# A change to a kernel

A Trainium2 kernel in raw Bass for eight cores. Each change is traced through the code before it is run; then its result is given, and at the end why.

## The inputs

From the reference program:

~~~python
kernel_name = 'mk_sandwich_d1_jaxref_r8_811da1'
~~~

The reference program's inputs, by name, type and shape, before any split over the cores:

~~~text
L0_attn_x: float32 [4, 1024, 128]
L0_attn_w_attn: float32 [384, 128]
L0_attn_b_attn: float32 [384]
L0_attn_w_proj: float32 [128, 128]
L0_attn_b_proj: float32 [128]
L0_attn_w_assign: float32 [64, 128]
L0_ffn_ln1_g: float32 [128]
L0_ffn_ln1_b: float32 [128]
L0_ffn_w_qkv: float32 [128, 384]
L0_ffn_b_qkv: float32 [384]
L0_ffn_w_o: float32 [128, 128]
L0_ffn_b_o: float32 [128]
L0_ffn_ln2_g: float32 [128]
L0_ffn_ln2_b: float32 [128]
L0_ffn_gate_w: float32 [128, 8]
L0_ffn_gate_b: float32 [8]
L0_ffn_W1: float32 [8, 128, 512]
L0_ffn_b1: float32 [8, 512]
L0_ffn_W2: float32 [8, 512, 128]
L0_ffn_b2: float32 [8, 128]
~~~

## The kernel

This version passes the check below. Parts that the changes do not touch are left out, as marked.

~~~python
import struct
from typing import Callable
from dataclasses import dataclass
import concourse.bass as bass
from concourse import mybir
from contextlib import ExitStack
P = 128
B, T, C = 4, 1024, 128
CORES = 8
OWN = B * T // CORES
H, D = 16, 8
HG, J = 4, 4
NT, NOWN = T // P, OWN // P
NCL, GS = 64, 32
NTPC = T // NCL
NCPG = GS // NTPC
NG = T // GS
E, DFF = 8, 512
FC = DFF // P
TK = T + NCL
PARTS = 3
# ... lines 22 to 28 stand in the diff
HW = 32
SCALE = float(D) ** -0.5
EPS = 1e-5
NEG = -1e30
TWO_ONES = struct.unpack("f", struct.pack("I", 0x3F803F80))[0]
fp32 = mybir.dt.float32
bf16 = mybir.dt.bfloat16
ALU = mybir.AluOpType
ACT = mybir.ActivationFunctionType
AX = mybir.AxisListType
def over(ap, n, axis=1):
    a = ap.unsqueeze(axis)
    s = list(a.shape)
    s[axis] = n
    return a.broadcast_to(s)
class Chain:
    def __init__(self, eng, sem):
        self.eng, self.sem, self.n = eng, sem, 0
    def __call__(self, ins):
        self.n += 1
        ins.then_inc(self.sem, 1)
        self.eng.wait_ge(self.sem, self.n)
class Buffers:
    pass
def program(nc, A, out):
    ctx = ExitStack()
    v = Buffers()
    with ctx:
        def sb(name, shape, dt=fp32):
            return ctx.enter_context(nc.sbuf_tensor(name, shape, dt))
        v.sem = lambda name: ctx.enter_context(nc.semaphore(name))
        dram = lambda name, shape: nc.dram_tensor(name, shape, bf16, kind="Internal").ap()
        v.q1_dram, v.k1_dram = (dram(f"{n}_parts1", [2, PARTS, D, H, 512]) for n in "qk")
        v.c1_dram = dram("c_parts1", [PARTS, D, H, NCL])
        v.q2_dram, v.k2_dram = (dram(f"{n}_parts2", [H * D, len(PAIRS), w]) for n, w in (("q", OWN), ("k", T)))
# ... lines 64 to 68 left out
        v.hT = sb("hT", [P, T])
        v.Qst = sb("Qst", [P, 2, HG, J, 512], bf16)
        v.Kst = sb("Kst", [P, HG, J, TK], bf16)
        v.K2 = v.Qst[:, 0, :, :, :].rearrange("p g j n -> p g (j n)").rearrange("p g (j n) -> p g j n", j=2)
        v.Q2 = sb("Q2", [P, HG, 2 * OWN], bf16)
        v.Vst = sb("Vst", [P, NT, H, HW])
        v.Vcl = sb("Vcl", [P, H // 2, 2 * HW])
        work = sb("work", [P, 2 * (T + TK) + PARTS * (T + TK) // 2])
# ... lines 77 to 80 left out
        v.QF, v.QR, v.KF, v.KR = (carve(w) for w in (T, T, TK, TK))
        v.Qp = carve(PARTS * T // 2).bitcast(bf16).rearrange("p (a n) -> p a n", a=PARTS)
        v.Kp = carve(PARTS * TK // 2).bitcast(bf16).rearrange("p (a n) -> p a n", a=PARTS)
# ... lines 84 to 86 left out
        v.rec = carve(4 * J)
# ... lines 88 to 90 left out
        v.bprow, v.borow = sb("bprow", [P, C]), sb("borow", [P, C])
        v.W1, v.W2 = sb("W1", [P, E, DFF]), sb("W2", [P, E, FC, C])
        v.b1T = sb("b1T", [P, E, FC])
        v.b2b = sb("b2b", [P, E, C])
        v.gw, v.gbrow, v.iota = sb("gw", [P, E]), sb("gbrow", [P, E]), sb("iota", [P, E])
        tabs = sb("tabs", [P, TABS])
        place[0] = 0
        def table(n):
            place[0] += n
            return tabs[:, place[0] - n:place[0]]
        v.tabs = tabs
        v.cols, v.qtab, v.ktab, v.ctab, v.ind = (table(n) for n in (8, GS, 2 * KSPAN, NCL, NOCT))
        (v.BQ1, v.BK1, v.BQ2, v.BK2, v.G1, v.B1, v.G2, v.B2) = range(8)
        v.bvrow = sb("bvrow", [P, 2, C])
        v.eps = sb("eps", [P, 1])
        v.stat, v.mv = sb("stat", [P, NT, 6]), sb("mv", [P, NT, 2])
        v.small, v.shift1 = sb("small", [P, 8, NT]), sb("shift1", [P, NT])
        v.lg, v.wt = sb("lg", [P, NT]), sb("wt", [P, NT])
        v.sm, v.wT, v.sm2 = sb("sm", [NT, P]), sb("wT", [NT, P]), sb("sm2", [NT, 2, E])
        v.Aw, v.cxT = sb("Aw", [P, NCL]), sb("cxT", [P, P])
        v.Mneg, v.Mres = ([sb(f"{n}{i}", [P, J * 4]) for i in range(2)] for n in ("Mneg", "Mres"))
        v.Mhalf = [sb(f"Mhalf{i}", [P, 2, J * 4]) for i in range(2)]
        v.Mpart = [sb(f"Mpart{i}", [P, PARTS * J * 4], bf16) for i in range(2)]
        v.MT = [sb(f"MT{i}", [PARTS * J * 4, P], bf16) for i in range(2)]
        v.was = sb("was", [P, NT, C])
        v.Y = v.was
        v.GL, v.red = sb("GL", [P, 6, NOWN, E]), sb("red", [P, 7, NOWN])
# ... lines 118 to 125 stand in the diff
        v.parts_ready = {(n, a): v.sem(f"{n}_part{a}_ready") for n in "qk" for a in range(PARTS)}
        v.kc_ready = v.sem("cluster_parts_ready")
        v.stored2 = v.sem("parts2_stored")
        v.stacked2 = [v.sem(f"stack2_{g}_loaded") for g in range(HG)]
        stages = [prepare1(A, v), attend1(A, v), prepare2(v), attend2(A, v), route(v), experts(v, out)]
        with nc.Block() as block:
            @block.sync
            def _(sp):
                for stage in stages:
                    stage.sync(sp)
            @block.scalar
            def _(act):
                for stage in stages:
                    stage.scalar(act)
            @block.gpsimd
            def _(pool):
                for stage in stages:
                    stage.gpsimd(pool)
            @block.vector
            def _(dve):
                for stage in stages:
                    stage.vector(dve)
            @block.tensor
            def _(pe):
                for stage in stages:
                    stage.tensor(pe)
@dataclass
# ... lines 153 to 158 left out
def nothing(eng):
    pass
def row_stats(dve, chain, v, src, n):
    for t in range(n):
        last = dve.bn_stats(v.stat[:, t, :], src(t))
    chain(last)
    for t in range(n):
        last = dve.bn_aggr(v.mv[:, t, :], v.stat[:, t, :])
    return last
def bank(v, i, n=2):
    return v.ps[:, i:i + n, :].rearrange("p a n -> p (a n)")
def sliding(ap, at, n, step, width):
    a = ap[:, at:at + width]
    return bass.AP(a.tensor, a.offset, [a.ap[0], [step, n], [1, width]])
def prepare1(A, v):
    S = {n: v.sem(f"p1_{n}") for n in (
        "x0", "x1", "ident", "w1", "was", "tabs", "bv", "const", "chain", "aggr", "root", "norm", "turned", "hT",
        "q_ps", "k_ps", "v_ps", "lg", "lgT", "shifted", "ex", "wT", "wback", "aw", "cx_ps", "cx", "ck",
        "qf", "kf", "qr", "kr", "kc", "values")}
    qm, km = A["c_qrows"].bitcast(bf16), A["c_krows"].bitcast(bf16)
    cols = lambda n: slice(n * 512, n * 512 + 512)
    KC = v.KF[:, T:TK]
    ready = v.parts_ready
    grouped = lambda ap: ap.rearrange("p (g s) -> p g s", s=GS)
    flat = lambda ap: ap.rearrange("p g j n -> p (g j) n")
    def sync(sp):
        rows = A["x"].rearrange("(t p) c -> p t c", p=P)
        for n in range(2):
            sp.dma_start(v.X[:, n * 4:n * 4 + 4, :], rows[:, n * 4:n * 4 + 4, :]).then_inc(S[f"x{n}"], 16)
        sp.dma_start(v.ident[:, :], A["c_ident"]).then_inc(S["ident"], 16)
# ... lines 189 to 209 stand in the diff
            act.activation(v.small[:, 0, n * 4:n * 4 + 4], v.mv[:, n * 4:n * 4 + 4, 1], ACT.Sqrt,
                           bias=v.eps[:, 0:1]).then_inc(S["root"], 1)
            if n:
# ... lines 213 to 218 stand in the diff
            act.wait_ge(S["kf"], n + 1)
            act.activation(v.Kp[:, 0, cols(n)], v.KF[:, cols(n)], ACT.Copy).then_inc(ready["k", 0], 1)
# ... lines 221 to 226 stand in the diff
                   .then_inc(S["cx"], 1)
            act.wait_ge(S["qr"], n + 1)
            act.activation(v.Qp[:, 1, cols(n)], v.QR[:, cols(n)], ACT.Copy).then_inc(ready["q", 1], 1)
            act.wait_ge(S["kr"], n + 1)
            act.activation(v.Kp[:, 1, cols(n)], v.KR[:, cols(n)], ACT.Copy).then_inc(ready["k", 1], 1)
# ... lines 232 to 241 stand in the diff
        chain(pool.memset(v.Vcl[:, :, :], 0.0))
# ... lines 243 to 261 stand in the diff
        for n in range(2):
            half = range(n * 4, n * 4 + 4)
            dve.wait_ge(S[f"x{n}"], 16)
            for t in half:
                last = dve.bn_stats(v.stat[:, t, :], v.X[:, t, :])
            chain(last)
            for t in half:
                last = dve.bn_aggr(v.mv[:, t, :], v.stat[:, t, :])
            last.then_inc(S["aggr"], 1)
            dve.wait_ge(S["root"], n + 1)
            chain(dve.reciprocal(v.small[:, 1, n * 4:n * 4 + 4], v.small[:, 0, n * 4:n * 4 + 4]))
            for t in half:
                dve.tensor_scalar(v.XN[:, t, :], v.X[:, t, :], v.mv[:, t, 0:1], v.small[:, 1, t:t + 1],
                                  ALU.subtract, ALU.mult).then_inc(S["norm"], 1)
        dve.wait_ge(S["was"], 16)
        dve.wait_ge(S["norm"], NT)
        chain(dve.tensor_tensor(v.was[:, :, :], v.was[:, :, :], v.XN[:, :, :], ALU.mult))
        dve.tensor_reduce(v.lg[:, :], v.was[:, :, :], AX.X, ALU.add).then_inc(S["lg"], 1)
        def value_q(n):
            dve.wait_ge(S["q_ps"], n + 1)
            dve.scalar_tensor_tensor(grouped(v.QF[:, cols(n)]), grouped(v.ps[:, 2 + n, :]), v.cols[:, v.BQ1:v.BQ1 + 1],
                                     over(v.qtab, NG // 2), ALU.add, ALU.mult).then_inc(S["qf"], 1)
        def value_k(n):
            dve.wait_ge(S["k_ps"], n + 1)
            dve.scalar_tensor_tensor(grouped(v.KF[:, cols(n)]), grouped(v.ps[:, 4 + n, :]), v.cols[:, v.BK1:v.BK1 + 1],
                                     sliding(v.ktab, n * KSPAN, NG // 2, NCPG, GS), ALU.add, ALU.mult).then_inc(S["kf"], 1)
        def rest_q(n):
            dve.wait_ge(ready["q", 0], n + 1)
            dve.wait_ge(S["qf"], n + 1)
            dve.tensor_tensor(v.QR[:, cols(n)], v.QF[:, cols(n)], v.Qp[:, 0, cols(n)], ALU.subtract).then_inc(S["qr"], 1)
        def rest_k(n):
            dve.wait_ge(ready["k", 0], n + 1)
            dve.wait_ge(S["kf"], n + 1)
            dve.tensor_tensor(v.KR[:, cols(n)], v.KF[:, cols(n)], v.Kp[:, 0, cols(n)], ALU.subtract).then_inc(S["kr"], 1)
        def last_q(n):
            dve.wait_ge(ready["q", 1], n + 1)
            dve.wait_ge(S["qr"], n + 1)
            dve.tensor_tensor(v.Qp[:, 2, cols(n)], v.QR[:, cols(n)], v.Qp[:, 1, cols(n)], ALU.subtract)\
               .then_inc(ready["q", 2], 1)
        def last_k(n):
            dve.wait_ge(ready["k", 1], n + 1)
            dve.wait_ge(S["kr"], n + 1)
            dve.tensor_tensor(v.Kp[:, 2, cols(n)], v.KR[:, cols(n)], v.Kp[:, 1, cols(n)], ALU.subtract)\
               .then_inc(ready["k", 2], 1)
# ... lines 306 to 330 left out
        chain(dve.scalar_tensor_tensor(KC, v.ps[:, 4, 0:NCL], v.cols[:, v.BK1:v.BK1 + 1], v.ctab, ALU.add, ALU.mult))
        kc = lambda part: v.Kp[:, part, T:TK]
        dve.tensor_copy(kc(0), KC).then_inc(v.kc_ready, 1)
        dve.wait_ge(v.kc_ready, 1)
        chain(dve.tensor_tensor(v.KR[:, T:TK], KC, kc(0), ALU.subtract))
        dve.tensor_copy(kc(1), v.KR[:, T:TK]).then_inc(v.kc_ready, 1)
        dve.wait_ge(v.kc_ready, 2)
        dve.tensor_tensor(kc(2), v.KR[:, T:TK], kc(1), ALU.subtract).then_inc(v.kc_ready, 1)
# ... lines 339 to 345 left out
        dve.tensor_tensor(v.Vst[:, :, :, 0:D], bank(v, 6).rearrange("p (t h d) -> p t h d", t=NT, h=H),
                          over(v.bvrow[:, 0, :].rearrange("p (h d) -> p h d", h=H), NT), ALU.add)
        for i in range(2):
            rows = slice(64 * i, 64 * i + 64)
            pairs = lambda ap: ap.rearrange("p (k i d) -> p k i d", i=2, d=D)[:, :, i, :]
            last = dve.tensor_tensor(v.Vcl[rows, :, HW * i:HW * i + D], pairs(v.ps[rows, 4, P:2 * P]),
                                     pairs(v.bvrow[rows, 0, :]), ALU.add)
        last.then_inc(S["values"], 1)
    def tensor(pe):
        pe.wait_ge(S["ident"], 16)
        for n in range(2):
            for t in range(n * 4, n * 4 + 4):
                pe.wait_ge(S["norm"], t + 1)
                last = pe.transpose(v.ps[:, n, t % 4 * C:t % 4 * C + C], v.XN[:, t, :], v.ident[:, :])
            last.then_inc(S["turned"], 1)
            pe.wait_ge(S["w1"], 16)
            pe.wait_ge(S["hT"], n + 1)
            pe.matmul(v.ps[:, 2 + n, :], v.w1[:, 0:C], v.hT[:, cols(n)], start=True, stop=True).then_inc(S["q_ps"], 1)
            pe.matmul(v.ps[:, 4 + n, :], v.w1[:, C:2 * C], v.hT[:, cols(n)], start=True, stop=True).then_inc(S["k_ps"], 1)
        pe.wait_ge(S["lg"], 1)
        pe.transpose(v.ps[0:NT, 0, 0:P], v.lg[:, :], v.ident[:, :]).then_inc(S["lgT"], 1)
        for t in range(NT):
            last = pe.matmul(v.ps[:, 6 + t // 4, t % 4 * C:t % 4 * C + C], v.hT[:, t * P:t * P + P],
                             v.w1[:, 2 * C:3 * C], start=True, stop=True)
        last.then_inc(S["v_ps"], 1)
        pe.wait_ge(S["wT"], 1)
        pe.transpose(v.ps[:, 0, 2 * P:2 * P + NT], v.sm[:, :], v.ident[0:NT, 0:NT]).then_inc(S["wback"], 1)
        pe.wait_ge(S["aw"], 1)
        for t in range(NT):
            at = t * NOCT
            last = pe.matmul(v.ps[:, 1, at:at + NOCT], v.XN[:, t, :], v.Aw[:, at:at + NOCT], start=True, stop=True)
        last.then_inc(S["cx_ps"], 1)
        pe.wait_ge(S["kf"], 1)
        pe.wait_ge(S["cx"], 1)
        pe.matmul(v.ps[:, 4, 0:NCL], v.w1[:, C:2 * C], v.cxT[:, 0:NCL], start=True, stop=True)
        pe.matmul(v.ps[:, 4, P:2 * P], v.cxT[:, :], v.w1[:, 2 * C:3 * C], start=True, stop=True).then_inc(S["ck"], 1)
    return Stage(sync, scalar, gpsimd, vector, tensor)
STACK = ((0, 3), (3, 2), (5, 1))
# ... lines 384 to 395 stand in the diff
    return eng.dma_start(dram[:, at[0]:at[-1] + 1:step, :], over(src, len(at)))
def head_rows(dram, g):
    return dram[g * J * D:(g + 1) * J * D].rearrange("(j d) i n -> (d i) j n", j=J)
def store_all(sp, qd, kd, v, S, stored, nq, nk):
    for a in range(PARTS):
        sp.wait_ge(S[f"q{a + 1}"], 1)
        store_part(sp, qd, 0, a, v.Qp[:, a, 0:nq]).then_inc(stored, 16)
        sp.wait_ge(S[f"k{a + 1}"], 1)
        store_part(sp, kd, 1, a, v.Kp[:, a, 0:nk]).then_inc(stored, 16)
def late_loads(A, v):
    return [(v.bvrow[:, 1, :], A["b_v2"].partition_broadcast(P)), (v.w2[:, :], A["w_qkv2"]),
            (v.wp[:, :], A["w_proj"]), (v.wo[:, :], A["w_o"]),
            (v.bprow[:, :], A["b_proj"].partition_broadcast(P)), (v.borow[:, :], A["b_o"].partition_broadcast(P)),
            (v.gw[:, :], A["gate_w"]),
            (v.gbrow[:, :], A["gate_b"].partition_broadcast(P)), (v.iota[:, :], A["c_iota"]),
            (v.b1T[:, :, :], A["b1T"]), (v.b2b[:, :, :].rearrange("p e c -> p (e c)"), A["b2"].partition_broadcast(P))]
def expert_loads(A, v):
    return [(v.W1[:, :, :], A["W1"].rearrange("e p f -> p e f")),
            (v.W2[:, :, :, :].rearrange("p e f c -> p (e f) c"), A["W2"].rearrange("e (f p) c -> p (e f) c", p=P))]
def attend1(A, v):
    S = {n: v.sem(f"a1_{n}") for n in (
        "s1_full", "s1_free", "chain", "split", "turn", "mt", "rows0", "rows1", "s2_full", "exp", "av", "osb",
        "over", "normed")}
    UNITS = 2 * HG
    QU = T // 2
    TILES = QU // P
    M = J * TILES
# ... lines 423 to 431 left out
    place = lambda u: (u % HG, u // HG)
    def order():
        steps, waiting, due = [], [], []
        pieces = 0
        def look_ahead(want, c=0):
            nonlocal pieces
            while pieces < min(want, UNITS * PIECES):
# ... lines 439 to 446 left out
        def values(n):
            for w in waiting[:n]:
                steps.append(("av", *w))
                if w[1] == CHUNKS - 1:
                    steps.append(("copy", w[0], 0))
                    due.append((w[0] * CHUNKS + w[1] + LAG + OVER_AFTER, "over", w[0], 0))
            del waiting[:n]
        look_ahead(START)
        for c in range(UNITS * CHUNKS):
            steps.append(("chunk", c // CHUNKS, c % CHUNKS))
            waiting.append((c // CHUNKS, c % CHUNKS))
            look_ahead(2 * PIECES + 2 + (c + 1) * PIECES // CHUNKS, c)
            if len(waiting) >= LAG and (waiting[0][1] or len(waiting) > LAG):
                values(1 if waiting[0][1] else CLUSTERS)
            for event in sorted(due):
                if event[0] <= c:
                    due.remove(event)
                    steps.append(event[1:])
        values(len(waiting))
        steps.extend(event[1:] for event in sorted(due))
        return steps
    STEPS = order()
    late = late_loads(A, v)
    v.n_late = 16 * len(late)
    v.attended1, v.n_attended1 = S["normed"], UNITS
    def sync(sp):
        sp.wait_ge(v.q_stored[0], 16 * PARTS)
# ... lines 474 to 486 stand in the diff
                load_queries(sp, v, 1, slice(0, HG), v.q_loaded[2])
            if u == 1:
                sp.wait_ge(v.k_stored[1], 16 * PARTS)
                load_keys(sp, v, 1, slice(0, HG), v.k_loaded[2])
            if u == 3:
                for dst, src in late:
                    sp.dma_start(dst, src).then_inc(v.late, 16)
        for s in range(SLOTS):
            sp.wait_ge(S[f"rows{s}"], 16 * (UNITS // SLOTS))
    def spare_bank(pe, turned, overs):
        for sem, n in (("mt", turned), ("normed", overs)):
            if n:
                pe.wait_ge(S[sem], n)
    def tensor(pe):
# ... lines 501 to 516 stand in the diff
                banks = v.ps[:, n1 % 2 * 2:n1 % 2 * 2 + 2, :]
                q0, k0 = k * P, h * 512 + k * P
                for j in range(J):
                    at = j % 2 * (P + NCL)
                    pe.matmul(banks[:, j // 2, at:at + P], Q[:, j, q0:q0 + P], K[:, j, k0:k0 + P],
                              start=True, stop=True)
                    last = pe.matmul(banks[:, j // 2, at + P:at + P + NCL], Q[:, j, q0:q0 + P],
                                     K[:, j, T:TK], start=True, stop=True)
                last.then_inc(S["s1_full"], 1)
                n1 += 1
            elif kind == "turn":
                pe.wait_ge(S["split"], u + 1)
                spare_bank(pe, turned, overs)
                pe.transpose(v.ps[0:PARTS * M, 7, 0:P // 2].bitcast(bf16), v.Mpart[u % SLOTS][:, 0:PARTS * M],
                             v.identb[:, :])\
                  .then_inc(S["turn"], 1)
                turned += 1
            elif kind == "chunk":
                if k == 0:
                    pe.wait_ge(S[f"rows{u % SLOTS}"], 16 * (u // SLOTS + 1))
                if n2 >= 2:
                    pe.wait_ge(S["exp"], n2 - 1)
                o = v.ps[:, 4 + n2 % 2, :]
                if k < 2:
                    for i in range(2):
                        last = pe.matmul(o[64 * i:64 * i + 64, :], K[:, 2 * k + i, T:TK],
                                         Q[:, 2 * k + i, :], start=True, stop=True)
                else:
                    q0, k0 = (k - 2) * P, h * 512 + (k - 2) * P
                    for j in range(J):
                        last = pe.matmul(o[:, j * P:j * P + P], K[:, j, k0:k0 + P], Q[:, j, q0:q0 + P],
# ... lines 548 to 550 left out
            elif kind == "av":
# ... lines 552 to 559 left out
                else:
                    t = k - 2
                    for j in range(J):
                        last = pe.matmul(v.ps[HW * j:HW * j + HW, 6, t * P:t * P + P],
                                         v.Vst[:, h * 4 + t, g * J + j, :], p[:, j * P:j * P + P],
# ... lines 565 to 573 left out
    def vector(dve):
        chain = Chain(dve, S["chain"])
        n1 = 0
        for kind, u, k in STEPS:
            s = u % SLOTS
            if kind == "piece":
# ... lines 580 to 583 left out
                dve.tensor_reduce(v.Mneg[s][:, :].rearrange("p (j t) -> p j t", j=J)[:, :, k],
# ... lines 585 to 587 left out
                if k == PIECES - 1:
                    m, r = v.Mneg[s][:, 0:M], v.Mres[s][:, 0:M]
                    part = [v.Mpart[s][:, a * M:a * M + M] for a in range(PARTS)]
# ... lines 591 to 595 left out
            elif kind == "turn":
# ... lines 597 to 599 left out
                dve.tensor_copy(v.MT[s][0:PARTS * M, :], v.ps[0:PARTS * M, 7, 0:P // 2].bitcast(bf16))\
                   .then_inc(S["mt"], 1)
            elif kind == "over":
                g, h = place(u)
                dve.wait_ge(S["over"], u + 1)
                heads = v.ps[:, 7, 0:QU].rearrange("p (t j r) -> p t j r", t=TILES, j=J)
                chain(dve.reciprocal(v.rec[:, 0:M], v.ps[:, 7, 0:QU].rearrange("p (n r) -> p n r", r=HW)[:, :, D]))
                att = v.XN[:, h * TILES:h * TILES + TILES, g * J * D:(g + 1) * J * D]
                dve.tensor_tensor(att.rearrange("p t (j d) -> p t j d", j=J), heads[:, :, :, 0:D],
                                  over(v.rec[:, 0:M].rearrange("p (t j) -> p t j", j=J), D, 3), ALU.mult)\
                   .then_inc(S["normed"], 1)
    def scalar(act):
        n = 0
        for kind, u, k in STEPS:
            if kind == "chunk":
                act.wait_ge(S["s2_full"], n + 1)
                if n >= RING:
                    act.wait_ge(S["av"], n - RING + 1)
                act.activation(v.ring[n % RING][:, :], v.ps[:, 4 + n % 2, :], ACT.Exp, scale=SCALE)\
                   .then_inc(S["exp"], 1)
                n += 1
            elif kind == "copy":
                act.wait_ge(S["av"], (u + 1) * CHUNKS)
                if u >= 2:
                    act.wait_ge(S["over"], u - 1)
                act.activation(v.Osb[u % 2][:, 0:QU], v.ps[:, 6, 0:QU], ACT.Copy).then_inc(S["osb"], 1)
    return Stage(sync, scalar, nothing, vector, tensor)
# ... lines 627 to 633 stand in the diff
    keys = lambda u: 512 // spans[u][2]
    stack = lambda u: v.Q2[:, spans[u][0]][:, 2 * spans[u][1]:2 * spans[u][1] + 2 * spans[u][2]].rearrange("p (j n) -> p j n", j=2)
# ... lines 636 to 642 stand in the diff
    SLOTS = 2
    def order():
        steps, waiting, due = [], [], []
        pieces = [(u, k) for u in range(UNITS) for k in range(pieces_of(u))]
        fills = [(u, k) for u in range(UNITS) for k in range(steps_of(u))]
        done = 0
        start = [sum(steps_of(w) for w in range(u)) for u in range(UNITS)]
# ... lines 650 to 656 stand in the diff
                u, k = pieces[done]
                steps.append(("piece", u, k))
                done += 1
                if k == pieces_of(u) - 1:
                    due.append((done + (0 if u == 0 else TURN_AFTER), "turn", u, 0))
                for event in sorted(due):
                    if event[0] <= done:
                        due.remove(event)
                        steps.append(event[1:])
        overs = []
# ... lines 667 to 673 stand in the diff
            waiting.append((u, k))
            if len(waiting) >= LAG + GROUP or c == len(fills) - 1:
                while len(waiting) >= (LAG + GROUP if c < len(fills) - 1 else 1):
                    for w in waiting[:GROUP]:
                        assert w[0] == waiting[0][0]
                    steps.append(("av", waiting[0][0], waiting[0][1] // GROUP))
                    last = waiting[GROUP - 1]
                    del waiting[:GROUP]
                    if last[1] == steps_of(last[0]) - 1:
                        steps.append(("copy", last[0], 0))
                        overs.append((c + OVER_AFTER, last[0]))
            for at, w in list(overs):
                if at <= c:
                    overs.remove((at, w))
                    steps.append(("over", w, 0))
        steps.extend(("over", w, 0) for at, w in overs)
        return steps
    STEPS = order()
    slots = [(kind, u) for kind, u, k in STEPS if kind in ("piece", "turn", "over")]
    turned, normed = ([slots.index((kind, u)) + 1 for u in range(UNITS)] for kind in ("turn", "over"))
    heavy = expert_loads(A, v)
    v.attended2, v.n_attended2 = S["slot_free"], len(slots)
    def sync(sp):
        def load(g):
            for i in range(2):
                rows = slice(64 * i, 64 * i + ROWS)
                for u in range(UNITS):
# ... lines 701 to 705 left out
        sp.wait_ge(v.stored2, 16 * 2 * PARTS)
        sp.wait_ge(v.ones_rows, v.n_ones_rows)
        for g in range(HG):
            load(g)
        sent = [0, 0]
        for u in range(UNITS):
            g, q0, nq = spans[u]
            R = PARTS * 2 * tiles(u)
            sp.wait_ge(S["slot_free"], turned[u])
            for i in range(2):
                sp.dma_start(stack(u)[64 * i + ROWS:64 * i + KROWS, :, :].rearrange("p j (t q) -> p (j t) q", q=P),
# ... lines 717 to 724 left out
    def tensor(pe):
# ... lines 726 to 730 left out
        for kind, u, k in STEPS:
            g, q0, nq = spans[u]
            Q, K = stack(u), v.K2[:, g]
            if kind == "piece":
# ... lines 735 to 738 left out
                for i in range(2):
                    rows = slice(64 * i, 64 * i + KROWS)
                    last = pe.matmul(banks[:, i, :], Q[rows, jp, t * P:t * P + P],
                                     K[rows, jp, half * 512:half * 512 + 512], start=True, stop=True)
                last.then_inc(S["slot_full"], 1)
                n1 += 1
            elif kind == "turn":
                R = PARTS * 4 * tiles(u)
# ... lines 747 to 751 left out
            elif kind == "fill":
# ... lines 753 to 757 left out
                for a in range(keys(u)):
                    for i in range(2):
                        rows = slice(64 * i, 64 * i + KROWS)
                        last = pe.matmul(v.ps[:, 4 + (n2 + i) % BANKS, a * nq:a * nq + nq],
                                         K[rows, jp, (kt + a) * P:(kt + a) * P + P], Q[rows, jp, :],
# ... lines 763 to 765 left out
            elif kind == "av":
# ... lines 767 to 770 left out
                for a in range(keys(u)):
                    kt = k * keys(u) + a
                    for j in range(J):
                        p = v.ring[(4 * (groups - 1) + j) % RING]
                        last = pe.matmul(v.ps[HW * j:HW * j + HW, 7, 0:nq], v.Vst[:, kt, g * J + j, :],
# ... lines 776 to 784 left out
    def vector(dve):
        chain = Chain(dve, S["chain"])
        n1 = 0
        for kind, u, k in STEPS:
# ... lines 789 to 808 left out
            elif kind == "turn":
                R = PARTS * 4 * tiles(u)
# ... lines 811 to 814 left out
            elif kind == "over":
                M = J * tiles(u)
                dve.wait_ge(S["slot_full"], n1)
                o = banks[:, 0, 0:nq]
                heads = o.rearrange("p (t j r) -> p t j r", t=tiles(u), j=J)
                if u:
                    dve.wait_ge(S["slot_free"], normed[u - 1])
                chain(dve.reciprocal(v.rec[:, 0:M], o.rearrange("p (n r) -> p n r", r=HW)[:, :, D]))
                t0 = q0 // P
                att = v.XN[:, t0:t0 + tiles(u), g * J * D:(g + 1) * J * D]
                dve.tensor_tensor(att.rearrange("p t (j d) -> p t j d", j=J), heads[:, :, :, 0:D],
                                  over(v.rec[:, 0:M].rearrange("p (t j) -> p t j", j=J), D, 3), ALU.mult)\
                   .then_inc(S["slot_free"], 1)
    def gpsimd(pool):
        chain = Chain(pool, S["chain_pool"])
        for u in range(UNITS):
            s, M = u % SLOTS, 4 * tiles(u)
            m, r = (x[s][:, 0:M].rearrange("p (i n) -> p i n", i=2) for x in (v.Mneg, v.Mres))
            by_part = v.Mpart[s][:, 0:PARTS * M].rearrange("p (i a n) -> p i a n", i=2, a=PARTS)
            part = [by_part[:, :, a, :] for a in range(PARTS)]
# ... lines 835 to 841 left out
    def scalar(act):
        n = groups = 0
        for kind, u, k in STEPS:
# ... lines 845 to 854 left out
            elif kind == "copy":
# ... lines 856 to 859 left out
                act.activation(v.Osb[u % 2][:, 0:nq], v.ps[:, 7, 0:nq], ACT.Copy).then_inc(S["osb"], 1)
# ... lines 861 to 863 left out
def prepare2(v):
    S = {n: v.sem(f"p2_{n}") for n in (
# ... lines 866 to 870 left out
    Q, QR, K, KR = v.QF[:, 0:OWN], v.QR[:, 0:OWN], v.KF[:, 0:T], v.KR[:, 0:T]
    std, rstd, rz, vz, r2, rr, shift = (v.small[:, k, :] for k in range(7))
    col = lambda k: v.cols[:, k:k + 1]
# ... lines 874 to 901 left out
    def scalar(act):
        act.wait_ge(S["att_turned"], 1)
        act.activation(v.hT[:, 0:512], v.ps[:, 6, :], ACT.Copy).then_inc(S["att0"], 1)
        for n, src in ((1, v.mv[:, :, 1]), (2, v.mv[:, :, 1]), (3, vz)):
            act.wait_ge(S["aggr"], n)
            act.activation(std, src, ACT.Sqrt, bias=v.eps[:, 0:1]).then_inc(S["root"], 1)
# ... lines 908 to 915 left out
        act.activation(v.Qp[:, 0, 0:OWN], Q, ACT.Copy).then_inc(S["q1"], 1)
        act.wait_ge(S["kf"], 1)
        act.activation(v.Kp[:, 0, 0:T], K, ACT.Copy).then_inc(S["k1"], 1)
        act.wait_ge(S["qr"], 1)
        act.activation(v.Qp[:, 1, 0:OWN], QR, ACT.Copy).then_inc(S["q2"], 1)
        act.wait_ge(S["kr"], 1)
        act.activation(v.Kp[:, 1, 0:T], KR, ACT.Copy).then_inc(S["k2"], 1)
    def gpsimd(pool):
        chain = Chain(pool, S["const"])
        pool.wait_ge(v.attended1, v.n_attended1)
        for rows in (slice(HW, 2 * HW), slice(3 * HW, P)):
            chain(pool.memset(v.Qst[rows, 0].bitcast(fp32), TWO_ONES))
        pool.wait_ge(S["q2"], 1)
        pool.tensor_tensor(v.Qp[:, 2, 0:OWN], QR, v.Qp[:, 1, 0:OWN], ALU.subtract).then_inc(S["q3"], 1)
# ... lines 930 to 932 left out
    def vector(dve):
        chain = Chain(dve, S["chain"])
        dve.wait_ge(S["att_turned"], 2)
        dve.tensor_copy(v.hT[:, 512:T], v.ps[:, 7, :]).then_inc(S["att1"], 1)
# ... lines 937 to 972 left out
        dve.tensor_scalar(v.hT[:, 512:T], v.ps[:, 3, :], col(v.G1), col(v.B1), ALU.mult, ALU.add)\
           .then_inc(S["hTv"], 1)
        dve.wait_ge(S["q_ps"], 1)
        dve.tensor_scalar(Q, v.ps[:, 0, :], col(v.BQ2), None, ALU.add).then_inc(S["qf"], 1)
        dve.wait_ge(S["k_ps"], 1)
        dve.tensor_scalar(K, bank(v, 4), col(v.BK2), None, ALU.add).then_inc(S["kf"], 1)
        dve.wait_ge(S["q1"], 1)
        dve.wait_ge(S["qf"], 1)
        dve.tensor_tensor(QR, Q, v.Qp[:, 0, 0:OWN], ALU.subtract).then_inc(S["qr"], 1)
        dve.wait_ge(S["k1"], 1)
        dve.wait_ge(S["kf"], 1)
        dve.tensor_tensor(KR, K, v.Kp[:, 0, 0:T], ALU.subtract).then_inc(S["kr"], 1)
        dve.wait_ge(S["k2"], 1)
        dve.tensor_tensor(v.Kp[:, 2, 0:T], KR, v.Kp[:, 1, 0:T], ALU.subtract).then_inc(S["k3"], 1)
        dve.wait_ge(S["v_ps"], 1)
        dve.tensor_tensor(v.Vst[:, :, :, 0:D], bank(v, 6).rearrange("p (t h d) -> p t h d", t=NT, h=H),
                          over(v.bvrow[:, 1, :].rearrange("p (h d) -> p h d", h=H), NT), ALU.add)
    def sync(sp):
        store_all(sp, qd, kd, v, S, v.stored2, OWN, T)
    return Stage(sync, scalar, gpsimd, vector, tensor)
def route(v):
    S = {n: v.sem(f"r_{n}") for n in (
        "att_turned", "att", "y_ps", "chain", "aggr", "root", "norm", "turned", "hT", "added")}
    std, rstd = v.small[:, 0, 0:NOWN], v.small[:, 1, 0:NOWN]
    col = lambda k: v.cols[:, k:k + 1]
# ... lines 998 to 1010 left out
    def scalar(act):
        act.wait_ge(S["att_turned"], 1)
        act.activation(v.hT[:, 0:OWN], v.ps[:, 4, :], ACT.Copy).then_inc(S["att"], 1)
# ... lines 1014 to 1037 left out
def experts(v, out):
    S = {n: v.sem(f"e_{n}") for n in (
# ... lines 1040 to 1143 left out
                    if t >= 1:
                        finish(t - 1)
            if e < E - 1:
                last.then_inc(S["added"], 1)
                dve.wait_ge(S["added"], e + 1)
        finish(NOWN - 1)
    def sync(sp):
        for t in range(NOWN):
            sp.wait_ge(S["fin"], t + 1)
            sp.dma_start(out[t * P:t * P + P, :], v.Z[:, t, :]).then_inc(S["stored"], 16)
        sp.wait_ge(S["stored"], 16 * NOWN)
    return Stage(sync, scalar, nothing, vector, tensor)
def constants(half):
    import numpy as np
    f = np.float32
    div = np.exp(np.arange(0, D, 2, dtype=f) * f(-np.log(10000.0) / D)).astype(f)
    def table(pos):
        ang = np.asarray(pos, f)[:, None] * div
        s = np.stack([np.sin(ang), np.cos(ang)], axis=-1).reshape(len(pos), D).astype(f)
        a = np.stack([s[:, :D // 2], s[:, D // 2:]], axis=-1).reshape(len(pos), D)
        return np.ascontiguousarray(np.tile(a, (1, H)).T)
    t = (np.arange(T) + half * OWN) % T
    c = (np.arange(NCL) + half * (OWN // NTPC)) % NCL
    p = np.arange(P)
    group, place = t // GS, t % GS
    g, r = np.arange(NG)[:, None], np.arange(GS)[:, None]
    qmask = np.concatenate([group[None] == g, place[None] == r]).astype(f)
# ... lines 1171 to 1179 stand in the diff
        "c_tables": [table(np.arange(GS)), table(t[0] // GS * NCPG + np.arange(KSPAN)),
# ... lines 1181 to 1188 stand in the diff
    import concourse.bacc as bacc
    from concourse.bass_utils import run_bass_kernel_spmd as run
    a = {n: np.asarray(x) for n, x in inputs.items()}
    ffn = lambda n: a["L0_ffn_" + n]
    ba, bq = a["L0_attn_b_attn"], ffn("b_qkv")
    shared = {
        "w_qkv1": a["L0_attn_w_attn"].T, "w_qkv2": ffn("w_qkv"),
        "w_proj": a["L0_attn_w_proj"].T, "b_proj": a["L0_attn_b_proj"], "w_o": ffn("w_o"), "b_o": ffn("b_o"),
        "b_v1": ba[2 * C:3 * C], "b_v2": bq[2 * C:3 * C], "gate_w": ffn("gate_w"), "gate_b": ffn("gate_b"),
        "W1": ffn("W1"), "W2": ffn("W2"), "b1T": ffn("b1").reshape(E, FC, P).transpose(2, 0, 1),
        "b2": ffn("b2").reshape(E * C),
    }
    cols = np.stack([ba[0:C], ba[C:2 * C], bq[0:C], bq[C:2 * C], ffn("ln1_g"), ffn("ln1_b"), ffn("ln2_g"),
                     ffn("ln2_b")], axis=1)
    maps = []
    for core in range(CORES):
        b, half = core // 2, core % 2
        m = dict(shared)
        m["x"] = np.roll(a["L0_attn_x"][b], -half * OWN, axis=0)
        m["w_assign"] = np.roll(np.repeat(a["L0_attn_w_assign"], NTPC, axis=0), -half * OWN, axis=0)
        m.update(constants(half))
        m["c_tabs"] = np.concatenate([cols, *m.pop("c_tables")], axis=1)
        maps.append({f"in_{n}": np.ascontiguousarray(x) for n, x in m.items()})
    nc = bacc.Bacc("TRN2", target_bir_lowering=False, num_devices=CORES)
    A = {n[3:]: nc.dram_tensor(n, x.shape, mybir.dt.from_np(x.dtype), kind="ExternalInput").ap()
         for n, x in maps[0].items()}
    out = nc.dram_tensor("out_dram", (OWN, C), fp32, kind="ExternalOutput").ap()
    program(nc, A, out)
    r = run(nc, maps, core_ids=list(range(CORES)))
    return np.concatenate([r.results[core]["out_dram"] for core in range(CORES)]).reshape(B, T, C)
~~~

## The check

Each version is built for the chip and then run in the instruction-level simulator with its race detector on. The run must end, and the outputs must be finite and agree with the reference within bounds. A version can fail by a data race, a semaphore race, a deadlock, NaN or inf, wrong values, a read of memory that it has not written, or a refusal by the build. The simulator fills memory that was never written with NaN and refuses most reads of bytes that still belong to an earlier tile.

## Change 1, to the kernel above

~~~diff
--- before.py
+++ after.py
@@ -22,7 +22,8 @@
 PAIRS = [(1, 3), (1, 2), (1, 1), (2, 1), (3, 1), (2, 2)]
 ROWS = len(PAIRS) * D
 KROWS = ROWS + PARTS
-MASK0 = 64
+MASKS = 64
+MAX0, MAX1 = MASKS + ROWS, MASKS + KROWS
 NOCT = P // NTPC
 KSPAN = (NG // 2 - 1) * NCPG + GS
 TABS = 8 + GS + 2 * KSPAN + NCL + NOCT
@@ -118,8 +119,8 @@
         v.EW = sb("EW", [P, NOWN, E])
         v.late = v.sem("late_loaded")
         v.experts_in = v.sem("experts_loaded")
-        v.mask_q, v.mask_k, v.mask_rest = (v.sem(f"mask_{n}_loaded") for n in ("q", "k", "rest"))
-        v.masked = v.sem("masks_copied")
+        v.mask_loaded, v.maxima_set = v.sem("masks_loaded"), v.sem("maxima_rows_loaded")
+        v.masked0, v.masked = v.sem("first_masks_copied"), v.sem("masks_copied")
         v.q_stored, v.k_stored = ([v.sem(f"{n}_parts_half{h}_stored") for h in range(2)] for n in "qk")
         v.c_stored, v.c_loaded = v.sem("cluster_parts_stored"), v.sem("cluster_parts_loaded")
         v.q_loaded, v.k_loaded = ([v.sem(f"{n}_stacked{i}_loaded") for i in range(3)] for n in "qk")
@@ -189,21 +190,26 @@
         sp.dma_start(v.w1[:, :], A["w_qkv1"]).then_inc(S["w1"], 16)
         sp.dma_start(v.was[:, :, :], A["w_assign"].rearrange("(t p) c -> p t c", p=P)).then_inc(S["was"], 16)
         sp.dma_start(v.tabs[:, :], A["c_tabs"]).then_inc(S["tabs"], 16)
+        sp.dma_start(v.Qst[0:MASKS, 0, 0, 0, :], qm[:, cols(0)]).then_inc(v.mask_loaded, 16)
+        sp.dma_start(v.Kst[0:MASKS, 0, 0, :], km).then_inc(v.mask_loaded, 16)
+        sp.dma_start(v.Qst[0:MASKS, 1, 0, 0, :], qm[:, cols(1)]).then_inc(v.mask_loaded, 16)
+        sp.dma_start(v.Qst[MAX0:MAX1].rearrange("p h g j n -> p (h g j n)"), A["c_zeros"].bitcast(bf16))          .then_inc(v.maxima_set, 16)
+        sp.dma_start(v.Kst[MAX0:MAX1].rearrange("p g j n -> p (g j n)"), A["c_ones"].bitcast(bf16)).then_inc(v.maxima_set, 16)
         sp.dma_start(v.bvrow[:, 0, :], A["b_v1"].partition_broadcast(P)).then_inc(S["bv"], 16)
-        sp.dma_start(flat(v.Qst[ROWS:P, 0, 0:2]), over(qm[:, cols(0)], 2 * J)).then_inc(v.mask_q, 16)
-        sp.dma_start(flat(v.Kst[ROWS:P, 0:2]), over(km, 2 * J)).then_inc(v.mask_k, 16)
-        sp.dma_start(v.Qst[MASK0:P, 1, 0, 0, :], qm[MASK0 - ROWS:, cols(1)]).then_inc(v.mask_rest, 16)
-        sp.dma_start(flat(v.Qst[ROWS:MASK0, 0, 2:4]), over(qm[0:MASK0 - ROWS, cols(0)], 2 * J)).then_inc(v.mask_rest, 16)
-        sp.dma_start(flat(v.Qst[ROWS:MASK0, 1]), over(qm[0:MASK0 - ROWS, cols(1)], 4 * J)).then_inc(v.mask_rest, 16)
-        sp.dma_start(flat(v.Kst[ROWS:MASK0, 2:4]), over(km[0:MASK0 - ROWS, :], 2 * J)).then_inc(v.mask_rest, 16)
         store(sp, 0)
-    def store(sp, n):
+    def store(eng, n):
         for a in range(PARTS):
-            sp.wait_ge(ready["q", a], n + 1)
-            sp.dma_start(v.q1_dram[n, a].rearrange("d h n -> h d n"), v.Qp[:, a, cols(n)]).then_inc(v.q_stored[n], 16)
-            sp.wait_ge(ready["k", a], n + 1)
-            sp.dma_start(v.k1_dram[n, a].rearrange("d h n -> h d n"), v.Kp[:, a, cols(n)]).then_inc(v.k_stored[n], 16)
-    v.store_parts1 = store
+            eng.wait_ge(ready["q", a], n + 1)
+            eng.dma_start(v.q1_dram[n, a].rearrange("d h n -> h d n"), v.Qp[:, a, cols(n)]).then_inc(v.q_stored[n], 16)
+            eng.wait_ge(ready["k", a], n + 1)
+            eng.dma_start(v.k1_dram[n, a].rearrange("d h n -> h d n"), v.Kp[:, a, cols(n)]).then_inc(v.k_stored[n], 16)
+    def copy_query_masks(act, g):
+        first = 0 if g else 1
+        act.activation(v.Qst[0:MASKS, 0, g, first:J], over(v.Qst[0:MASKS, 0, 0, 0, :], J - first), ACT.Copy)
+    def copy_key_masks(act, g):
+        first = 0 if g else 1
+        act.activation(v.Kst[0:MASKS, g, first:J].bitcast(fp32), over(v.Kst[0:MASKS, 0, 0, :].bitcast(fp32), J - first),
+                       ACT.Copy).then_inc(v.masked0, 1)
     def scalar(act):
         for n in range(2):
             act.wait_ge(S["aggr"], n + 1)
@@ -213,6 +219,8 @@
                 act.activation(v.small[:, 7, 0:1], v.eps[:, 0:1], ACT.Exp)
             act.wait_ge(S["turned"], n + 1)
             act.activation(v.hT[:, cols(n)], v.ps[:, n, :], ACT.Copy).then_inc(S["hT"], 1)
+        act.wait_ge(v.mask_loaded, 48)
+        copy_query_masks(act, 0)
         for n in range(2):
             act.wait_ge(S["qf"], n + 1)
             act.activation(v.Qp[:, 0, cols(n)], v.QF[:, cols(n)], ACT.Copy).then_inc(ready["q", 0], 1)
@@ -221,6 +229,7 @@
             if n == 0:
                 act.wait_ge(S["shifted"], 1)
                 act.activation(v.wT[:, :], v.sm[:, :], ACT.Exp).then_inc(S["ex"], 1)
+                copy_key_masks(act, 0)
             else:
                 act.wait_ge(S["cx_ps"], 1)
                 act.activation(v.cxT[:, :].rearrange("p (a c) -> p a c", a=2), over(v.ps[:, 1, 0:NCL], 2), ACT.Copy)\
@@ -232,10 +241,9 @@
         for a in range(PARTS):
             act.wait_ge(v.kc_ready, a + 1)
             act.dma_start(v.c1_dram[a].rearrange("d h n -> h d n"), v.Kp[:, a, T:TK]).then_inc(v.c_stored, 16)
-        act.wait_ge(v.c_stored, 16 * PARTS)
-        for row, n in STACK:
-            act.dma_start(flat(v.Kst[row * D:(row + n) * D, :, :, T:TK]), v.c1_dram[0:n].rearrange("a d h n -> (a d) h n"))\
-               .then_inc(v.c_loaded, 16)
+        store(act, 1)
+        copy_query_masks(act, 1)
+        copy_key_masks(act, 1)
     def gpsimd(pool):
         chain = Chain(pool, S["const"])
         chain(pool.memset(v.Vst[:, :, :, D:HW], 0.0))
@@ -243,19 +251,17 @@
         chain(pool.memset(v.Vst[:, :, :, D:D + 1], 1.0))
         chain(pool.memset(v.Vcl[0:64, :, D:D + 1], 1.0))
         chain(pool.memset(v.Vcl[64:P, :, HW + D:HW + D + 1], 1.0))
+        pool.wait_ge(S["values"], 1)
+        pool.wait_ge(v.mask_loaded, 48)
+        for g in (2, 3):
+            pool.tensor_copy(v.Qst[0:MASKS, 0, g], over(v.Qst[0:MASKS, 0, 0, 0, :], J))
+            pool.tensor_copy(v.Kst[0:MASKS, g].bitcast(fp32), over(v.Kst[0:MASKS, 0, 0, :].bitcast(fp32), J))                .then_inc(v.masked, 1)
+        for g in range(HG):
+            first = 0 if g else 1
+            pool.tensor_copy(v.Qst[0:MASKS, 1, g, first:J], over(v.Qst[0:MASKS, 1, 0, 0, :], J - first)).then_inc(v.masked, 1)
+        pool.wait_ge(v.masked, 2 + HG)
         for rows in (slice(HW, 2 * HW), slice(3 * HW, P)):
             chain(pool.memset(v.Q2[rows].bitcast(fp32), 0.0))
-        pool.wait_ge(S["values"], 1)
-        pool.wait_ge(v.mask_q, 16)
-        pool.wait_ge(v.mask_k, 16)
-        pool.wait_ge(v.mask_rest, 64)
-        for g in (2, 3):
-            pool.tensor_copy(v.Qst[MASK0:P, 0, g], over(v.Qst[MASK0:P, 0, 0, 0, :], J))
-            pool.tensor_copy(v.Kst[MASK0:P, g].bitcast(fp32), over(v.Kst[MASK0:P, 0, 0, :].bitcast(fp32), J))\
-                .then_inc(v.masked, 1)
-        for g in range(HG):
-            first = 0 if g else 1
-            pool.tensor_copy(v.Qst[MASK0:P, 1, g, first:J], over(v.Qst[MASK0:P, 1, 0, 0, :], J - first)).then_inc(v.masked, 1)
     def vector(dve):
         chain = Chain(dve, S["chain"])
         dve.memset(v.eps[:, :], EPS)
@@ -384,12 +390,16 @@
 def load_queries(eng, v, h, gs, sem):
     for a, (row, n) in enumerate(STACK):
         src = v.q1_dram[h, a, :, gs.start * J:gs.stop * J, :].rearrange("d j n -> d (j n)")
-        eng.dma_start(v.Qst[row * D:(row + n) * D, h, gs].rearrange("p g j n -> p (g j n)"), over(src, n, 0)).then_inc(sem, 16)
+        eng.dma_start(v.Qst[MASKS + row * D:MASKS + (row + n) * D, h, gs].rearrange("p g j n -> p (g j n)"), over(src, n, 0)).then_inc(sem, 16)
 def load_keys(eng, v, h, gs, sem):
     for row, n in STACK:
         src = v.k1_dram[h, 0:n, :, gs.start * J:gs.stop * J, :].rearrange("a d j n -> (a d) j n")
-        eng.dma_start(v.Kst[row * D:(row + n) * D, gs, :, h * 512:h * 512 + 512].rearrange("p g j n -> p (g j) n"),
+        eng.dma_start(v.Kst[MASKS + row * D:MASKS + (row + n) * D, gs, :, h * 512:h * 512 + 512].rearrange("p g j n -> p (g j) n"),
                       src).then_inc(sem, 16)
+def load_clusters(eng, v):
+    for row, n in STACK:
+        eng.dma_start(v.Kst[MASKS + row * D:MASKS + (row + n) * D, :, :, T:TK].rearrange("p g j n -> p (g j) n"),
+                      v.c1_dram[0:n].rearrange("a d h n -> (a d) h n")).then_inc(v.c_loaded, 16)
 def store_part(eng, dram, side, a, src):
     at = [i for i, pair in enumerate(PAIRS) if pair[side] == a + 1]
     step = at[1] - at[0] if len(at) > 1 else 1
@@ -474,13 +484,14 @@
         load_queries(sp, v, 0, slice(0, 1), v.q_loaded[0])
         sp.wait_ge(v.k_stored[0], 16 * PARTS)
         load_keys(sp, v, 0, slice(0, 1), v.k_loaded[0])
+        sp.wait_ge(v.c_stored, 16 * PARTS)
+        load_clusters(sp, v)
         load_queries(sp, v, 0, slice(1, HG), v.q_loaded[1])
         load_keys(sp, v, 0, slice(1, HG), v.k_loaded[1])
-        v.store_parts1(sp, 1)
         for u in range(UNITS):
             g, h = place(u)
             sp.wait_ge(S["mt"], u + 1)
-            sp.dma_start(v.Qst[ROWS:KROWS, h, g].rearrange("p j (t q) -> p (j t) q", q=P),
+            sp.dma_start(v.Qst[MAX0:MAX1, h, g].rearrange("p j (t q) -> p (j t) q", q=P),
                          v.MT[u % SLOTS][0:PARTS * M, :]).then_inc(S[f"rows{u % SLOTS}"], 16)
             if u == 0:
                 sp.wait_ge(v.q_stored[1], 16 * PARTS)
@@ -501,16 +512,16 @@
         n1 = n2 = turned = overs = 0
         for kind, u, k in STEPS:
             g, h = place(u)
-            Q, K = v.Qst[:, h, g], v.Kst[:, g]
+            Q, K = v.Qst[0:MAX1, h, g], v.Kst[0:MAX1, g]
             if kind == "piece":
                 if k == 0:
                     pe.wait_ge(v.q_loaded[2 if h else min(g, 1)], 16 * PARTS)
                     pe.wait_ge(v.k_loaded[2 if h else min(g, 1)], 16 * PARTS)
                     pe.wait_ge(v.c_loaded, 16 * PARTS)
-                    pe.wait_ge(v.mask_q, 16)
-                    pe.wait_ge(v.mask_k, 16)
-                    if u >= 2:
-                        pe.wait_ge(v.mask_rest, 64)
+                    pe.wait_ge(v.maxima_set, 32)
+                    if u < 2:
+                        pe.wait_ge(v.masked0, u + 1)
+                    else:
                         pe.wait_ge(v.masked, u - 1)
                 if n1 >= 2:
                     pe.wait_ge(S["s1_free"], n1 - 1)
@@ -627,7 +638,7 @@
 def attend2(A, v):
     S = {n: v.sem(f"a2_{n}") for n in (
         "slot_full", "slot_free", "chain", "chain_pool", "joined", "split", "rows0", "rows1", "s2_full", "exp", "av", "osb")}
-    cuts = [(128, 128, 256)] + [(256, 256)] * (HG - 2) + [(256, 128, 128)]
+    cuts = [(128, 128, 128, 128)] + [(256, 256)] * (HG - 2) + [(256, 128, 128)]
     spans = [(g, sum(cuts[g][:i]), cuts[g][i]) for g in range(HG) for i in range(len(cuts[g]))]
     UNITS = len(spans)
     tiles = lambda u: spans[u][2] // P
@@ -636,7 +647,7 @@
     loads_of = lambda g: 16 * 2 * (1 + sum(span[0] == g for span in spans))
     steps_of = lambda u: NT // keys(u) * 2
     pieces_of = lambda u: tiles(u) * 2 * 2
-    LEAD, SHORTEST = 4, 2
+    LEAD, TURN_LEAD = 6, 3
     TURN_AFTER, OVER_AFTER = 3, 1
     LAG, GROUP = 2, 2
     RING, BANKS = len(v.ring), 3
@@ -650,7 +661,7 @@
         want = [max(sum(pieces_of(w) for w in range(u + 1)) for u in range(UNITS) if max(0, start[u] - LEAD) <= c)
                 for c in range(len(fills))]
         for c in reversed(range(len(fills) - 1)):
-            want[c] = max(want[c], want[c + 1] - 1 - (c < 4 * SHORTEST and c % 2))
+            want[c] = max(want[c], want[c + 1] - 1 - (c < 16 and c % 2))
         def look_ahead(want):
             nonlocal done
             while done < min(want, len(pieces)):
@@ -667,7 +678,7 @@
         for c, (u, k) in enumerate(fills):
             look_ahead(want[c])
             for event in sorted(due):
-                if start[event[2]] <= c + LEAD - 1:
+                if start[event[2]] <= c + TURN_LEAD:
                     due.remove(event)
                     steps.append(event[1:])
             steps.append(("fill", u, k))
@@ -1171,9 +1182,6 @@
     allowed = np.concatenate([np.concatenate([group[None] == g, c[None] < g * NCPG], 1),
                               np.concatenate([place[None] <= r, np.ones((GS, NCL), bool)], 1)])
     kmask = np.where(allowed, f(0), f(NEG))
-    maxima = np.ones((MASK0 - ROWS, 1), f)
-    qrows = np.concatenate([maxima * np.zeros(T, f), qmask])
-    krows = np.concatenate([maxima * np.ones(TK, f), kmask])
     upper = lambda a: np.ascontiguousarray((np.ascontiguousarray(a, f).view(np.uint32) >> 16).astype(np.uint16))
     return {
         "c_ident": np.eye(P, dtype=f),
@@ -1181,8 +1189,10 @@
                      table(t[T // 2] // GS * NCPG + np.arange(KSPAN)), table(c),
                      (np.arange(NOCT)[None, :] == p[:, None] // NTPC).astype(f)],
         "c_iota": np.tile(np.arange(E, dtype=f), (P, 1)),
-        "c_qrows": upper(qrows),
-        "c_krows": upper(krows),
+        "c_qrows": upper(qmask),
+        "c_krows": upper(kmask),
+        "c_zeros": upper(np.zeros((PARTS, 2 * H * 512))),
+        "c_ones": upper(np.ones((PARTS, H * TK))),
     }
 def kernel(**inputs):
     import numpy as np
~~~

### Trace

1. The hunks, in order.
 - Constants: `MASK0` goes; `MASKS = 64`, MAX0 = 64+48 = 112, MAX1 = 64+51 = 115.
 - Semaphores: `mask_q/k/rest` become `mask_loaded`, `maxima_set` and `masked0`; `masked` stays.
 - prepare1 sync: three mask DMAs, plus zeros and ones into rows 112..114 of Qst and Kst. `store` takes an engine, and two ACT mask copies are defined.
 - scalar: mask copies inserted; the wait on `c_stored` and the cluster loads removed; `store(act, 1)` added.
 - gpsimd: mask copies on rows 0..63, Q2 memsets moved behind them.
 - loads: 64 rows of offset, new `load_clusters`.
 - attend1 sync and tensor: maxima rows move, operands become rows 0..114, waits change.
 - attend2: cuts, LEAD, TURN_LEAD, thinning constant.
 - constants: `c_zeros`, `c_ones`, masks only.

2. Shapes. `qmask` has NG+GS = 32+32 = 64 rows, so `qm[:, cols(0)]` is [64,512], matching `v.Qst[0:MASKS, 0, 0, 0, :]`. `km` is [64,1088], matching a Kst row. `c_zeros` is [3, 2·16·512 = 16384], and Qst per partition is 2·4·4·512 = 16384. `c_ones` is [3, 16·1088 = 17408], and Kst holds 4·4·1088 = 17408. All are uint16 viewed as bf16; 1.0 becomes 0x3F80.

3. Is every byte of `v.Kst[0:MAX1, g]` and `v.Qst[0:MAX1, h, g]` written before the PE reads it? Rows 0..63 are masks, rows 64..111 come from STACK (3+2+1 = 6 blocks of 8 rows) through `load_keys` and `load_queries`, and rows 112..114 come from the constants. Columns T:TK of rows 64..111 come from `load_clusters`. No gap remains in 0..114, and rows 115..127 are not named by the matmul.

4. Waits for masks. `mask_loaded` gets 3·16 = 48, and both readers wait for the full 48. `maxima_set` gets 32, waited in full. Unit 0 (g0,h0) waits masked0 ≥ 1, carried by `copy_key_masks(act, 0)`; the query copy precedes it in ACT's strict FIFO. Unit 1 waits 2. Pool increments: g2→1, g3→2, then h=1 groups →3..6. Unit 2 waits 1, unit 3 waits 2, unit 4 (g0,h1) waits 3, unit 7 waits 6. Each matches its group, and j=0 rows, loaded directly, are covered because the copier waited 48.

5. Does copying bf16 pairs as fp32 on ACT change bits? A danger is a pair with only its low half NEG, which is a subnormal. Group rows change at multiples of 32 columns, cluster rows at even counts, so those pairs are uniform. Rows `place <= r` go from 0 to NEG inside a pair at even r (bits 0xF1490000, normal) and from NEG back to 0 only between column 31 and column 32, never inside a pair. 0xF149F149 is finite too. The copies are exact. Outputs [64,3,544] and [64,4,544] match the broadcast inputs, and j=0 of g=0 is skipped by `first = 1`, so source and output do not overlap.

6. Cluster path. ACT stores three parts, 16 each, on `c_stored`; sp waits `16 * PARTS` and then issues three DMAs on `c_loaded`; the PE waits 48. The DRAM read therefore follows the completed write. Nothing that ACT needs before the c stores lies behind this sp wait: sp's earlier loads were all issued already, and `store(sp, 0)` needs only the first halves.

7. `store(act, 1)`: does ACT block on itself? It waits ready[q,0..1] ≥ 2, incremented by ACT in the finished loop, and ready[q,2] ≥ 2 from DVE `last_q(1)`, which needs ready[q,1] = 2 and qr = 2. These precede. sp at u == 0 waits `q_stored[1]` and at u == 1 `k_stored[1]`, both 48. Units 4 and up wait on `q_loaded[2]`, `k_loaded[2]`, so prepare2's rewriting of Qp and Kp, after `attended1`, follows those reads transitively.

8. Maxima rows. The MT DMA writes `Qst[MAX0:MAX1, h, g]` after mt ≥ u+1. That follows the unit's pieces, which waited `maxima_set` 32, so the zero fill cannot land late and the piece reads have ended. Chunks wait on `rows`. Row ranges of mask copies and loads are disjoint (0..63 against 64..111).

9. Pool order. The memsets on Q2 now follow `pool.wait_ge(S["values"], 1)`. Chain counts: Vst, Vcl, Vst, Vcl, Vcl = 5, then Q2 = 6 and 7. DVE overwrites Vcl, so an unprinted line should wait on pool's `const`. If it named 7, pool and DVE would block each other; 5 covers everything DVE and the PE need from Vst and Vcl. That line is left out (in 306 to 330 or 339 to 345), so nothing is claimed from it. For Q2 itself, its loads wait on `stored2`, which includes q3; that DMA waits on Pool's later subtract, and each Q2 memset is chained, so it completed first.

10. attend2 schedule. Units: 4+2+2+3 = 11; starts 0,4,8,12,16,24,... With 128 queries `keys` = 4, so 4 fills and 4 pieces; GROUP = 2 divides 4, so the assert holds. `want` from c = 10 (24 pieces) backward: c9 = 22, c8 = 21, c7 = 19, c6 = 18, c5 = 16, c4 = 15, c3 = 13, c2 = 12, c1 = 10, c0 = 9.

11. Are turns early enough? Unit 0 turns as piece 4 is issued. Unit 1 ends at piece 8; at c=1, start 4 ≤ 1+3 emits its turn, before its fill at c=4. Unit 2 ends at 12, due at 15, emitted at c=4, before c=8. Unit 3 ends at 16 (c5), due at 19 (c7), before c=12. In general pieces finish by start−6 and the turn comes by start−3. Slot reuse: unit 2's first piece (piece 9) follows turn 0, and unit 3's (piece 13, c=3) follows turn 1. The last unit's start is below len, so no event is left in `due`.

12. Counts derived from units: `loads_of(0)` = 16·2·(1+4), and `load(g)` runs over the units, so it scales. `sent` is counted per slot, so 11 units being odd needs no division. rec uses M = 4 of 16. Overs land one fill after the copy, with copies at least 4 fills apart except at the end, where the previous unit's copy came at the last unit's second fill.

13. Later reuse of Qst: prepare2's ones memset waits `attended1` = 8 units, after all PE reads; rows 48..50 and 112..114 receive ones as before, and attend2's row numbering (`64 * i`) was not altered.

14. Weighing. No certain fault appears. The riskiest new access is the PE read of rows 0..114 in units 0 and 1, closed by `pe.wait_ge(v.masked0, u + 1)` with `maxima_set` 32 and `c_loaded` 48. The remaining doubt is the unprinted wait on `const` in step 9, which would be a deadlock. The forecast is a pass.

Verdict before the run: it passes the check (chance of passing: 80 in 100).

### Result

The version passed the check.

## Why change 1 passed

A near version failed with a data race:

~~~text
RaceCondition: Serialization hazard (Pool instruction with Q7 core 2 writing SBUF partitions 32-47 then Pool instruction with Q7 core 0 writing SBUF partitions 32-47): the earlier instruction is Pool instruction #17 and engine Pool is only synchronized with Pool instructions through #9 when the current instruction issues; two Q7 cores both reading, or both writing, the same 16 SBUF partitions at the same time can corrupt data and hang the Pool engine (seen on trn2 hardware). Make the Pool engine wait for the earlier instruction's completion before it issues the current one.
Earlier instruction:
[cut]
~~~

From that version to this one:

~~~diff
--- before.py
+++ after.py
@@ -260,4 +260,5 @@
             first = 0 if g else 1
             pool.tensor_copy(v.Qst[0:MASKS, 1, g, first:J], over(v.Qst[0:MASKS, 1, 0, 0, :], J - first)).then_inc(v.masked, 1)
+        pool.wait_ge(v.masked, 2 + HG)
         for rows in (slice(HW, 2 * HW), slice(3 * HW, P)):
             chain(pool.memset(v.Q2[rows].bitcast(fp32), 0.0))
~~~

The place most likely to break is the Pool queue, where the change puts mask copies on rows 0 to 63 (`v.Qst[0:MASKS, ...]`) directly ahead of the Q2 memsets on `slice(HW, 2 * HW)` and `slice(3 * HW, P)`.

A Pool instruction starting at partition 0 gives partitions 32-47 to core 2. A memset starting at partition 32 gives the same partitions to core 0. Both write, and Pool's program order does not hold one core behind another; the GPSIMD page says consecutive Pool instructions are no barrier between cores, and the message adds that two cores both writing the same 16 partitions can corrupt data and hang the engine. Different tensors (Qst and Q2) do not help.

`pool.wait_ge(v.masked, 2 + HG)` closes it. `masked` gets two counts from g = 2, 3 and four from the `HG` loop, 6 in all, so every counted copy has completed before the first memset issues. The uncounted Qst copies for g = 2, 3 use the same cores on the same rows as the counted copies behind them.

The near version differs only by that wait. Its message names core 2, then core 0, both writing partitions 32-47, with Pool synchronized only through #9 at issue of the later one. The pair is likely the last mask copy (#17) and the first Q2 memset.

On a chip. No chip run of this version is shown, and a pass in the simulator leaves that open.

The trace in hindsight. The forecast was right, but its reasons missed the real risk. Step 9 treated the Pool order only as a matter of `values`, the chain counts and Q2's later loads. It never asked which Q7 cores serve partitions 32-63 in a copy starting at 0 and a memset starting at 32, and never quoted `pool.wait_ge(v.masked, 2 + HG)`. Step 14 therefore named the wrong riskiest access.

Step 11 holds on a recount: turn 0 comes at piece 4, ahead of unit 2's first piece (piece 9), and turn 1 comes at c=1, ahead of unit 3's first piece (piece 13, at c=3).

Step 9's doubt over the unprinted `const` wait is settled: no deadlock.

To carry over. When Pool instructions are added or moved next to others whose operands start at a different partition, map each one's Q7 cores from its own start partition and require a completion wait wherever two cores reach the same 16 partitions, even in different tensors.
